# A change to a kernel

A Trainium2 kernel in raw Bass. Each change is traced through the code before it is run; then its result is given, and at the end why.

## The inputs

The reference program's inputs, by name, type and shape:

~~~text
x: float32 [3125, 256]
src: int32 [103125]
dst: int32 [103125]
L0_gnn_Wq: float32 [256, 256]
L0_gnn_Wk: float32 [256, 256]
L0_gnn_Wv: float32 [256, 256]
L0_gnn_ln_g: float32 [256]
L0_gnn_ln_b: float32 [256]
L0_gnn_W1: float32 [256, 1024]
L0_gnn_b1: float32 [1024]
L0_gnn_alpha: float32 [1024]
L0_gnn_W2: float32 [1024, 256]
L0_gnn_b2: float32 [256]
L0_mix_Wqkv: float32 [768, 256]
L0_mix_bqkv: float32 [768]
L0_mix_Wproj: float32 [256, 256]
L0_mix_bproj: float32 [256]
L0_mix_temperature: float32 [1, 8, 1, 1]
L0_ffn_Wr: float32 [256, 8]
L0_ffn_br: float32 [8]
L0_ffn_ln_g: float32 [8, 256]
L0_ffn_ln_b: float32 [8, 256]
L0_ffn_W1: float32 [8, 256, 1024]
L0_ffn_b1: float32 [8, 1024]
L0_ffn_W2: float32 [8, 1024, 256]
L0_ffn_b2: float32 [8, 256]
~~~

## The kernel

This version passes the check below. Parts that the changes do not touch are left out, as marked.

~~~python
from contextlib import ExitStack
import numpy as np
import concourse.bass as bass
from concourse import mybir
F32 = mybir.dt.float32
BF16 = mybir.dt.bfloat16
I32 = mybir.dt.int32
ALU = mybir.AluOpType
ACT = mybir.ActivationFunctionType
AX = mybir.AxisListType
ds = bass.ds
N = 3125
F = 256
FC = F // 128
TP = 125
NT = N // TP
U = 5
HG = 4
DG = F // HG
# ... lines 20 to 33 left out
L = 8
NB = -(-EDGES // L)
NBP = -(-NB // 128)
TILES = -(-(NB - 1 + N) // 128)
N_STEPS = TILES + NT - 1
# ... lines 39 to 43 left out
RING = 4
# ... lines 45 to 49 left out
NEX = 8
HID = 4 * F
HB = HID // 128
MT = 128
# ... lines 54 to 60 left out
EPS = 1e-5
# ... lines 62 to 68 left out
    def __init__(self, eng, sem, base=0):
        self.eng, self.sem, self.base, self.n = eng, sem, base, 0
# ... lines 71 to 74 left out
def bcast(ap, *shape):
    return ap.broadcast_to(list(shape))
def over_tiles(eng, body, n=NT, unroll=U):
    rounds = n // unroll
# ... lines 79 to 87 left out
def wait(eng, sem, value):
    if not isinstance(value, int) or value > 0:
        eng.wait_ge(sem, value)
def psum_turn(u, j):
    return u if j == 0 else u - 1
# ... lines 93 to 100 left out
        for sem in self.held:
            self.nc.gpsimd.sem_clear(sem)
            self.nc.release_semaphore(sem)
    def sb(self, name, shape, dt=F32):
        return self.stack.enter_context(self.nc.sbuf_tensor(name, list(shape), dt))
    def ps(self, name, shape, dt=F32):
        return self.stack.enter_context(self.nc.psum_tensor(name, list(shape), dt))
    def sem(self, name):
        self.held.append(self.nc.alloc_semaphore(name))
        return self.held[-1]
# ... lines 111 to 125 left out
def stage_project(nc, a, t):
    R = 3
    PARTS = (0, 2, 5, 10, 15, 20, NT)
    GROUPS = (0, 2, 5, 15, NT)
    NBX = NBP + 1
    x = t.mix
    with Memory(nc) as s:
        mean, rstd = s.sb("mean", [TP, NT]), s.sb("rstd", [TP, NT])
        wqkv = s.sb("wqkv", [128, FC, 3 * F])
        wst, wpst = s.sb("wst", [128, 6, F]), s.sb("wpst", [128, FC, F])
        st, var = s.sb("st", [TP, NT, 6]), s.sb("var", [TP, NT])
        std, tmp = s.sb("std", [TP, NT]), s.sb("tmp", [TP, 5, NT])
# ... lines 138 to 140 left out
        high, low = (s.sb(n, [128, NBX * L], I32) for n in ("high", "low"))
# ... lines 142 to 151 left out
        count, count_w = s.sb("count", [1, N_STEPS]), s.sb("count_w", [NT, N_STEPS])
        win_end, win_id = s.sb("win_end", [NT, 1]), s.sb("win_id", [NT, 1])
        before, last_tile = s.sb("before", [NT, TILES]), s.sb("last_tile", [NT, 3])
# ... lines 155 to 162 left out
        x_in, c_in, g_in, w_in = s.sems("x_in", len(PARTS) - 1), s.sem("c_in"), s.sem("g_in"), s.sem("w_in")
        edge_in, small_in = s.sem("edge_in"), s.sem("small_in")
        stats_done, var_ready, std_ready, rstd_ready = (s.sem(n) for n in ("stats_done0", "var_ready", "std_ready", "rstd_ready"))
        xn_ready, turned, xnT_ready, kv_made, kv_ready, q_made, q_ready = (
            s.sem("p_" + n) for n in ("xn", "turned", "xnT", "kv_made", "kv", "q_made", "q"))
# ... lines 168 to 175 left out
        block = s.block()
# ... lines 177 to 185 left out
        def _(sp):
# ... lines 187 to 193 left out
            C = NBP * L
# ... lines 195 to 233 left out
        def _(pool):
            pool.memset(zero[:, :], 0.0)
            pool.memset(tail[:, 0:2 * T3C], 0.0)
            pool.memset(tail[:, 2 * T3C:].bitcast(F32), 20000.0).then_inc(fills_ready, 1)
            pool.memset(t.mix.slv_acc[:, :, :, :], 0.0)
            for coef in (t.mix.coef_v, t.mix.coef_n):
                pool.memset(coef[:, :, :, :, :], 0.0)
# ... lines 241 to 391 left out
        def _(act):
# ... lines 393 to 395 left out
            def root(g):
                at = slice(GROUPS[g], GROUPS[g + 1])
                act.wait_ge(var_ready, g + 1)
                act.activation(std[:, at], var[:, at], ACT.Sqrt).then_inc(std_ready, 1)
# ... lines 400 to 404 left out
            def keep_late(i):
                what, b, c = banks[i]
                act.wait_ge(late_turned, i + 1)
                if what == "mix":
                    to, src = t.w_late[:, b, c * 384:(c + 1) * 384], late_ps[:, 0:384]
                else:
                    to, src = t.wproj[:, b, :], late_ps[:, 0:F]
                act.activation(to, src, ACT.Copy).then_inc(late_kept, 1)
            def load_late(u):
# ... lines 414 to 417 left out
                elif u == 5:
                    act.dma_start(t.late_bias[:, 0:2 * F], a["L0_mix_bqkv"][F:3 * F].partition_broadcast(TP)).then_inc(w_in, 16)
                    act.dma_start(t.late_bias[:, 2 * F:3 * F], a["L0_mix_bqkv"][0:F].partition_broadcast(TP)).then_inc(w_in, 16)
                elif u == 6:
                    act.dma_start(t.identb[:, :], a["c_identb"]).then_inc(w_in, 16)
                    act.dma_start(x.pair3[:, :], a["c_pair3"]).then_inc(x.c_in, 16)
                elif u == 7:
                    act.dma_start(x.pair4[:, :], a["c_pair4"]).then_inc(x.c_in, 16)
                    act.dma_start(x.pairT[:, :, :], a["c_pairT"]).then_inc(x.c_in, 16)
# ... lines 427 to 432 stand in the diff
            root(0)
            for u in range(NT):
                load_late(u)
                act.wait_ge(turned, u + 1)
                act.activation(t.xnT[:, u, :], turn_ps[u % 2][:, :, :].rearrange("p k n -> p (k n)"), ACT.Copy).then_inc(xnT_ready, 1)
                if u == 0:
                    root(1)
# ... lines 440 to 450 left out
        def _(pe):
            def turn(u):
                pe.wait_ge(xn_ready, u + 1)
                wait(pe, xnT_ready, u - 1)
                for k in range(FC):
                    last = pe.transpose(turn_ps[u % 2][:, k, :], xn_t[u % R][0:TP, k * 128:(k + 1) * 128], t.ident[0:TP, 0:TP])
                last.then_inc(turned, 1)
# ... lines 458 to 499 left out
        self.arrived, self.src, self.grow, self.factor, self.turn_ps = arrived, src, grow, factor, turn_ps
# ... lines 501 to 571 left out
def stage_edges_and_mix(nc, a, t):
    x = t.mix
    with Memory(nc) as s:
# ... lines 575 to 602 left out
        biased = spare(TP, F)
# ... lines 604 to 633 left out
        y_ps, norm_ps = ([b[:, at:at + FC * TP].rearrange("p (k n) -> p k n", k=FC) for b in y_banks] for at in (0, FC * TP))
# ... lines 635 to 640 left out
        q_ready, q_read, reduced, scored, top_ready, less_ready, exp_ready, val_ready, act_val_ready, folded, folding, sum_ready, part_ready, carrier = (
            s.sem("e_" + n) for n in ("q", "q_read", "reduced", "scored", "top", "less", "exp", "val", "act_val", "folded", "folding", "sum", "part", "carrier"))
        level_split, level_in = s.sem("level_split"), s.sem("level_in")
        c_in, x_in, added, iotas = x.c_in, s.sems("q_x_in", 2), s.sem("added"), s.sem("iotas")
        late_ready, late_read = s.sem("late_ready"), s.sem("late_read")
        ksq_ready, v1_ready, kf_ready, kphi_ready, g_ready, g_kept, g_turned, g_read, slv_ready, slv_read, fixed = (
            s.sem("k_" + n) for n in ("sq", "v1", "f", "phi", "g", "g_kept", "g_turned", "g_read", "slv", "slv_read", "fixed"))
        rs_ready, m_half, m_ready, c_order, coef_ready = (s.sem(n) for n in ("rs_ready", "m_half", "m_ready", "coef_order", "coef_ready"))
        qT_ready, qf_ready, qphi_ready, y_summed, log_ready, inv_ready, y_ready, out_ready, biased_ready = (
            s.sem("q_" + n) for n in ("T2", "f", "phi", "sum", "log", "inv", "y", "out", "biased"))
# ... lines 651 to 655 left out
        block = s.block()
# ... lines 657 to 695 left out
        def _(dve):
# ... lines 697 to 730 left out
            def weigh(n):
                dve.wait_ge(w_ready, n + 1)
                dve.tensor_tensor(val[n % 2][:, :, :, 0:DG],
                                  ring[:, n % RING, 0:L // 2, F:2 * F].rearrange("p s (h d) -> p s h d", h=HG),
                                  bcast(w_ps[n % 2].unsqueeze(3), 128, L // 2, HG, DG), ALU.mult).then_inc(val_ready, 1)
# ... lines 736 to 840 left out
            def onto_x(u):
                dve.wait_ge(x_in[u % 2], 16 * (u // 2 + 1))
                dve.wait_ge(biased_ready, u + 1)
                dve.tensor_tensor(t.x_all[:, u, :], x_tile[u % 2], biased, ALU.add).then_inc(added, 1)
# ... lines 845 to 877 left out
            dve.memset(one_col[:, 1:2], 1.0 / N).then_inc(iotas, 1)
            dve.memset(t.nneg[:, 0:1], 1.0).then_inc(iotas, 1)
# ... lines 880 to 895 stand in the diff
                if now:
                    times_q(n, 0)
# ... lines 898 to 932 left out
        def _(act):
# ... lines 934 to 943 left out
            def exps(n):
# ... lines 945 to 949 left out
                act.activation(act_val[n % 2][:, :, DG, :], less[n % 2][:, L // 2:, :].rearrange("p s h -> p h s"), ACT.Exp,
                               scale=1.0 / float(F) ** 0.5).then_inc(exp_ready, 1)
# ... lines 952 to 996 left out
            def invert(u):
                act.wait_ge(y_summed, u + 1)
                wait(act, y_ready, u)
                for to, of in ((slice(0, 64), slice(64, 128)), (slice(64, 128), slice(0, 64))):
                    act.activation(inv[to, :, :], norm_ps[u % 2][of, :, :], ACT.Ln).then_inc(log_ready, 1)
                act.wait_ge(log_ready, 2 * u + 2)
                act.activation(inv[:, :, :], inv[:, :, :], ACT.Exp, scale=-1.0).then_inc(inv_ready, 1)
# ... lines 1004 to 1112 left out
            def turn(u):
                wait(pe, biased_ready, u - 1)
                for b in range(FC):
                    pe.transpose(qT_ps[:, b, :], q_.unit[u % 2][:, b * 128:(b + 1) * 128], t.ident[0:TP, 0:TP])
                q_.pe_turn(pe, u, t.identb).then_inc(q_.turned, 1)
# ... lines 1118 to 1192 left out
def stage_merge(nc, a, t):
# ... lines 1194 to 1197 left out
    with Memory(nc) as s:
# ... lines 1199 to 1232 left out
        block = s.block()
        @block.sync
        def _(sp):
            f = t.ffn
            for n in range(MR):
                if n % RUN == 0:
                    tile = six(t.step_g, n // RUN, mybir.EngineType.SP, TILES - 1)
# ... lines 1240 to 1245 stand in the diff
                            (f.w2, a["L0_gnn_W2"].rearrange("(k p) n -> p k n", p=128)),
                            (f.wr, a["L0_ffn_Wr"].rearrange("(k p) n -> p k n", p=128))):
                sp.dma_start(ap[:, :, :], src).then_inc(f.w_in, 16)
# ... lines 1249 to 1311 left out
        def _(pool):
            pool.memset(t.ffn.zeros[:, :], 0.0).then_inc(t.ffn.zeros_ready, 1)
            pool.wait_ge(w_ready, 1)
            for n in range(N_STEPS):
                pool.wait_ge(load_in[n % MR], 16 * (n // MR + 1))
                wait(pool, step_ready, n - 2)
                pool.tensor_tensor(scaled[n % 3][:, :].rearrange("p (h d) -> p h d", h=HG),
                                   loaded[:, n % MR, :].rearrange("p (h d) -> p h d", h=HG),
                                   bcast(weights[:, n, :].unsqueeze(2), 128, HG, DG + 1), ALU.mult).then_inc(scaled_ready, 1)
        @block.vector
        def _(dve):
# ... lines 1323 to 1365 left out
            dve.scalar_tensor_tensor(run[:, :, :].rearrange("t h p -> t (h p)"), run[:, :, :].rearrange("t h p -> t (h p)"), -1e20,
                                     m[:, :, :].rearrange("t h p -> t (h p)"), ALU.max, ALU.subtract).then_inc(less_ready, 1)
            dve.tensor_copy(local[:, :], local_ps).then_inc(local_ready, 1)
            dve.wait_ge(cleared, 1)
            for b in range(N_STEPS // RUN):
                window = six(t.step_w, b, mybir.EngineType.DVE, NT - 1)
                for n in range(b * RUN, (b + 1) * RUN):
                    dve.wait_ge(step_ready, n + 1)
# ... lines 1374 to 1400 stand in the diff
    f.zeros_ready, f.zero_out = m.sem("zeros_ready"), m.sem("zero_out")
    return f
def stage_graph_ffn(nc, a, t):
    with Memory(nc) as s:
# ... lines 1405 to 1439 stand in the diff
            sp.dma_start(r.keep[:, :], a["c_keep"][0, :].partition_broadcast(TP)).then_inc(r.c_in, 16)
            sp.dma_start(r.tri[:, :], a["c_tri"]).then_inc(r.c_in, 16)
            sp.dma_start(r.tile_at[:, :], a["c_tile_at"]).then_inc(r.c_in, 16)
            sp.dma_start(r.node[:, :], a["c_win_node"]).then_inc(r.c_in, 16)
            sp.dma_start(r.unused[:, :], a["c_unused"]).then_inc(r.c_in, 16)
            lo = NEX * HB
            sp.dma_start(r.tab_in[0:lo, :], a["L0_ffn_b1"].rearrange("e (b p) -> (e b) p", p=128)).then_inc(r.c_in, 16)
            sp.dma_start(r.tab_in[lo:lo + NEX * FC, :], a["L0_ffn_ln_g"].rearrange("e (k p) -> (e k) p", p=128)).then_inc(r.c_in, 16)
            sp.dma_start(r.tab_in[lo + NEX * FC:, :], a["L0_ffn_ln_b"].rearrange("e (k p) -> (e k) p", p=128)).then_inc(r.c_in, 16)
            for u in range(NT):
                sp.wait_ge(x_ready, u + 1)
                sp.dma_start(t.x_sum[1 + u * TP:1 + (u + 1) * TP, :], t.x_all[:, u, :]).then_inc(t.sum_out, 16)
# ... lines 1452 to 1655 stand in the diff
    r.tile_at, r.unused = m.sb("tile_at", [1, NMT]), m.sb("unused", [128, 1])
    r.tab_in = m.sb("tab_in", [NEX * HB + 2 * NEX * FC, 128])
    r.c_in = m.sem("r_c_in")
    return r
def stage_experts(nc, a, t, out):
    with Memory(nc) as m:
        tile_ex = m.sb("tile_ex", [1, NMT], I32)
        table = m.sb("ex_table", [128, NEX, SW])
        w1 = m.sb("e_w1_all", [128, NEX, FC, HID])
        w2 = m.sb("e_w2_all", [128, NEX, HB, F])
        w_in, b2_in = m.sems("e_w_in", NEX), m.sem("e_b2_in")
# ... lines 1667 to 1672 left out
        with Memory(nc) as s:
            keep, tri, node, tile_at, unused, tab_in = t.route.keep, t.route.tri, t.route.node, t.route.tile_at, t.route.unused, t.route.tab_in
            c_in = t.route.c_in
            top, first = s.sb("top", [TP, NT, NEX]), s.sb("first", [TP, NT])
# ... lines 1677 to 1680 left out
            diff, p2, den = s.sb("diff", [TP, NT]), s.sb("p2", [TP, NT]), s.sb("r_den", [TP, NT])
            tot, upto, at = s.sb("tot", [TP, NEX, NT]), s.sb("upto", [TP, NEX, NT]), s.sb("at", [TP, NEX, NT])
            size, size_i = s.sb("size", [TP, 4, NEX]), s.sb("size_i", [TP, 2, NEX], I32)
# ... lines 1684 to 1697 left out
            dve_order, picked, counted, diff_ready, p2_ready, tab_turned = (
# ... lines 1699 to 1703 left out
            block = s.block()
            @block.sync
            def _(sp):
                sp.wait_ge(t.sum_out, NT * 16)
                sp.wait_ge(t.rows_out, NT * 16)
                for ex in range(RES):
                    load_weights(sp, ex)
                    if ex == 0:
                        sp.dma_start(table[:, :, HB + 2 * FC:], a["L0_ffn_b2"].partition_broadcast(128)).then_inc(b2_in, 16)
# ... lines 1713 to 1745 left out
            def _(dve):
                order = Order(dve, dve_order)
                L = t.logits
# ... lines 1749 to 1827 left out
        with Memory(nc) as s:
# ... lines 1829 to 1903 left out
                def body(n, j, i):
                    if within(n + 2, NMT):
                        prepare(*later(n, j, i, 2))
                    wait(dve, y_out, (n - 1) * 16)
                    wait(dve, y_weighted, n)
                    dve.wait_ge(y_ready, n + 1)
                    dve.tensor_tensor(y[:, :], y_ps[j % 2][:, 0:F], small[j][:, HB + 2 * FC:SW], ALU.add).then_inc(y_read, 1)
                    dve.wait_ge(y_read, n + 1)
                    dve.tensor_scalar(yw[j % 2][:, :], y[:, :], share[:, n, :], None, ALU.mult).then_inc(y_weighted, 1)
# ... lines 1913 to 1917 left out
            def _(act):
                act.preload_act_table(ACT.Gelu)
                def second(n, j, i):
                    ex = act.value_load(tile_ex[0:1, ds(n, 1)], min_val=0, max_val=NEX - 1)
                    act.wait_ge(w_have, ex + 1)
                    wait(act, y_ready, n - 1)
                    act.activation(now2[j % 2][:, :, :].rearrange("p b f -> p (b f)"), w2[:, ex, :, :].rearrange("p b f -> p (b f)"),
                                   ACT.Copy).then_inc(now2_ready, 1)
# ... lines 1926 to 1933 left out
                def body(n, j, i):
                    if within(n + 1, NMT):
                        gelus(*later(n, j, i, 1))
                    if within(n + 2, NMT):
                        second(*later(n, j, i, 2))
# ... lines 1939 to 1943 left out
            def _(pe):
                def turn(n, j, i):
                    pe.wait_ge(x_in[j], i * 16 + 16)
                    for k in range(FC):
                        mm = pe.transpose(turn_ps[j % 2][:, k, :], xr[j][:, k * 128:(k + 1) * 128], t.ident[:, :])
                    mm.then_inc(turned, 1)
                def hidden(n, j, i):
# ... lines 1951 to 1958 left out
                def body(n, j, i):
# ... lines 1960 to 1974 left out
def mix_memory(m):
# ... lines 1976 to 1981 left out
    x.coef_v, x.coef_n = (m.sb(n, [128, 2, 2, HM // 2, DM]) for n in ("coef_v", "coef_n"))
    x.g_norm = m.sb("g_norm", [PB, HM, NPB, DM])
# ... lines 1984 to 1990 stand in the diff
def load_blocks(sp, t, n):
    to, loaded = t.mix.blocks[n % (AHEAD + 1)], t.mix.blocks_in[n % (AHEAD + 1)]
    first = load_step(sp, t.first_block, n, NB - 1)
    sp.dma_start(to[1:128, :], t.t3[ds(first, 127), :]).then_inc(loaded, 16)
    sp.dma_start(to[0:1, :], t.t3[ds(first + T3R, 1), :]).then_inc(loaded, 16)
def build(nc, a, out):
    def dram(name, shape, dt=F32):
        return nc.dram_tensor(name, shape, dt, kind="Internal").ap()
# ... lines 1999 to 2005 left out
        t.ident, t.identb = m.sb("ident", [128, 128]), m.sb("identb", [128, 128], BF16)
        t.ones, t.iota, t.pcol = m.sb("ones", [128, 128]), m.sb("iota", [128, 128]), m.sb("pcol", [128, 1])
        t.logits = m.sb("logits", [TP, NT, NEX])
        t.rows_out, t.sum_out = m.sem("rows_out"), m.sem("sum_out")
        t.route = route_memory(m)
# ... lines 2011 to 2029 left out
            t.work = e.sb("work", [128, HB * TP + U * F])
            t.acc = e.sb("acc", [TP, NT, HG * (DG + 1)])
# ... lines 2032 to 2046 left out
    low = pair.astype(mybir.dt.np(BF16))
# ... lines 2048 to 2076 left out
~~~

## The check

Each version is built for the chip and then run in the instruction-level simulator with its race detector on. The run must end, and the outputs must be finite and agree with the reference within bounds. A version can fail by a data race, a semaphore race, a deadlock, NaN or inf, wrong values, a read of memory that it has not written, or a refusal by the build. The simulator fills memory that was never written with NaN and refuses most reads of bytes that still belong to an earlier tile.

## Change 1, to the kernel above

~~~diff
--- before.py
+++ after.py
@@ -427,6 +427,7 @@
                 elif u == 8:
                     act.dma_start(x.q_factor[:, :], a["L0_mix_temperature"][0, :, 0, 0].partition_broadcast(TP)).then_inc(x.c_in, 16)
                     act.dma_start(x.proj_bias[:, :], a["L0_mix_bproj"].partition_broadcast(TP)).then_inc(x.c_in, 16)
+                    act.dma_start(x.gnn_beta[:, :], a["L0_gnn_ln_b"].partition_broadcast(TP)).then_inc(x.c_in, 16)
                 elif u == 9:
                     for i in range(3):
                         act.dma_start(x.level_own[4 * i:4 * i + 4, :], a["c_ident"][0:4, 0:4]).then_inc(x.c_in, 16)
@@ -880,16 +881,17 @@
             dve.memset(t.nneg[:, TILES + 1:], 1.0).then_inc(iotas, 1)
             dve.memset(off_by[:, 0, :], 1.0).then_inc(iotas, 1)
             dve.tensor_scalar(off_by[:, 1, :], t.iota[0:1, :], -1.0, None, ALU.mult).then_inc(iotas, 1)
-            dve.wait_ge(c_in, 8 * 16)
+            dve.wait_ge(c_in, 9 * 16)
             dve.tensor_scalar(less_place[:, :], t.iota[:, 0:TILES], -128.0, t.pcol[:, :], ALU.mult, ALU.subtract).then_inc(places, 1)
             for n in range(AHEAD + 1):
                 compare(n)
             dve.tensor_copy(x.level_at[:, :].rearrange("p (j n) -> p j n", j=4), bcast(x.level_own[:, :].unsqueeze(2), 12, 4, TP)
                             ).then_inc(fixed, 1)
             dve.tensor_scalar(x.q_factor[:, :], x.q_factor[:, :], SCALE * SCALE, None, ALU.mult).then_inc(fixed, 1)
+            dve.tensor_tensor(x.proj_bias[:, :], x.proj_bias[:, :], x.gnn_beta[:, :], ALU.add).then_inc(fixed, 1)
             for kind in range(2):
                 late(0, kind)
-            dve.wait_ge(fixed, 2)
+            dve.wait_ge(fixed, 3)
             for n in range(TILES + 1):
                 now, old = n < TILES, n > 0
                 mix(n, 0, 0)
@@ -1240,6 +1242,7 @@
                 load_rows(sp, n, tile[n % RUN])
             sp.dma_start(f.cols_in[0:HB, :], a["L0_gnn_b1"].rearrange("(b p) -> b p", p=128)).then_inc(f.small_in, 16)
             sp.dma_start(f.cols_in[HB:2 * HB, :], a["L0_gnn_alpha"].rearrange("(b p) -> b p", p=128)).then_inc(f.small_in, 16)
+            sp.dma_start(f.cols_in[2 * HB:, :], a["L0_gnn_b2"].rearrange("(k p) -> k p", p=128)).then_inc(f.small_in, 16)
             for ap, name in ((f.gamma, "L0_gnn_ln_g"), (f.beta, "L0_gnn_ln_b"), (f.b2, "L0_gnn_b2"), (f.br, "L0_ffn_br")):
                 sp.dma_start(ap[:, :], a[name].partition_broadcast(TP)).then_inc(f.small_in, 16)
             for ap, src in ((f.w1, a["L0_gnn_W1"].rearrange("(k p) n -> p k n", p=128)),
@@ -1374,27 +1377,31 @@
                     wait(dve, step_read, n)
                     at = t.acc[:, window[n % RUN], :]
                     dve.tensor_tensor(at, at, step_ps[n % 3][:, 0:FD], ALU.add).then_inc(step_read, 1)
-def over_pipeline(eng, body):
-    def rounds(i):
-        for j in range(U):
-            def at(d, i=i, j=j):
-                k = j + d
-                tile = i * U + k
-                return (tile, k % U, i + k // U) if not isinstance(tile, int) or 0 <= tile < NT else None
-            body(at)
-    rounds(-1)
-    rounds(0)
-    with eng.Fori(1, NT // U - 1) as i:
-        rounds(i)
-    rounds(NT // U - 1)
-    rounds(NT // U)
+GROUPS = (1, 2, 4, 4, 4, 4, 3, 2, 1)
+MOST = max(GROUPS)
+def group_of(u):
+    at = 0
+    for g, size in enumerate(GROUPS):
+        if u < at + size:
+            return g, u - at, at
+        at += size
+def turned_at(slot):
+    if slot < 0:
+        return [0] if slot == -1 else []
+    if slot >= NT:
+        return []
+    g, i, at = group_of(slot)
+    if g + 1 == len(GROUPS):
+        return []
+    size, first = GROUPS[g + 1], at + GROUPS[g]
+    return list(range(first + i * size // GROUPS[g], first + (i + 1) * size // GROUPS[g]))
 def ffn_memory(m, t):
     f = Shared()
     spare = t.ring[:, :, :, :].rearrange("p r s f -> p (r s f)").rearrange("p (s j f) -> p s j f", j=4, f=F)
     f.w1 = spare[:, 8:10, :, :].rearrange("p s j f -> p (s j f)").rearrange("p (k n) -> p k n", k=FC)
     f.w2 = spare[:, 10:12, :, :].rearrange("p s j f -> p (s j) f")
     f.zeros = spare[:, 12:14, :, :].rearrange("p s j f -> p (s j f)")[:, 0:F]
-    f.cols_in = m.sb("g_cols_in", [2 * HB, 128])
+    f.cols_in = m.sb("g_cols_in", [2 * HB + FC, 128])
     f.gamma, f.beta, f.b2 = m.sb("gamma", [TP, F]), m.sb("beta", [TP, F]), m.sb("g_b2", [TP, F])
     f.wr, f.br = m.sb("wr", [128, FC, NEX]), m.sb("br", [TP, NEX])
     f.small_in, f.w_in, f.xn_in = m.sem("g_small_in"), m.sem("g_w_in"), m.sem("g_xn_in")
@@ -1405,35 +1412,41 @@
         spare = t.ring[:, :, :, :].rearrange("p r s f -> p (r s f)").rearrange("p (s j f) -> p s j f", j=4, f=F)
         f = t.ffn
         w1, w2, cols_in, gamma, beta, b2, wr, br = f.w1, f.w2, f.cols_in, f.gamma, f.beta, f.b2, f.wr, f.br
-        cols = s.sb("g_cols", [128, 2, HB])
-        eps = s.sb("eps", [TP, 1])
-        def slots(name, shape):
-            return [s.sb(f"{name}{j}", shape) for j in range(U)]
-        z = slots("z", [TP, F])
-        s1 = [t.work[0:TP, HB * TP + j * F:HB * TP + (j + 1) * F] for j in range(U)]
-        s0 = [spare[0:TP, 14, i, :] for i in range(4)] + [spare[0:TP, 13, 2, :]]
-        r1 = [spare[0:TP, 15, i, :] for i in range(4)] + [spare[0:TP, 13, 3, :]]
-        hid = [spare[:, i, :, :].rearrange("p j f -> p (j f)")[:, 0:HB * TP].rearrange("p (b n) -> p b n", b=HB) for i in range(U)]
-        branch = [spare[0:TP, U + i // 4, i % 4, :] for i in range(U)]
-        scaled1, plus, scaled2 = (spare[0:TP, U + 1, i, :] for i in (1, 2, 3))
-        fin = spare[0:TP, U + 2, 0, :]
-        r1T, zT = (spare[:, U + 2, i, 0:FC * TP].rearrange("p (k n) -> p k n", k=FC) for i in (1, 2))
-        low = t.work[:, 0:HB * TP].rearrange("p (b n) -> p b n", b=HB)
-        den = slots("den", [TP, 2, HG])
+        cols = s.sb("g_cols", [128, 2 * HB + FC])
+        slope = cols[:, HB:2 * HB]
+        side, side_bias, less_b2 = s.sb("g_side", [128, HB]), s.sb("g_side_bias", [128, HB]), s.sb("g_less_b2", [128, FC])
+        beta_b2, eps = s.sb("g_beta_b2", [TP, F]), s.sb("eps", [TP, 1])
+        def slots(name, shape, n):
+            return [s.sb(f"{name}{j}", shape) for j in range(n)]
+        FRONT, KEPT, BACK = 4, 12, 5
+        branch, s0, z, zT = (slots(n, w, k) for n, w, k in (("g_branch", [TP, F], FRONT), ("g_s0_", [TP, F], FRONT), ("z", [TP, F], BACK),
+                                                            ("g_zT", [128, FC, TP], 2)))
+        den = slots("den", [TP, 2, HG], 6)
+        s1 = [t.work[0:TP, HB * TP + j * F:HB * TP + (j + 1) * F] for j in range(BACK)]
+        r1 = [spare[0:TP, 13 + i // 4, i % 4, :] for i in range(KEPT)]
+        hid = [spare[:, 4 * i:4 * i + 4, :, :].rearrange("p s j f -> p (s j f)")[:, 0:HB * MOST * TP].rearrange("p (b n) -> p b n", b=HB)
+               for i in range(2)]
+        r1T = slots("r1T", [128, FC, MOST * TP], 2)
+        scaled1, scaled2 = s.sb("g_scaled1", [TP, F]), s.sb("g_scaled2", [TP, F])
         STATS = range(4)
-        st, mv, std, rstd = ([slots(f"{n}{b}", [TP, w]) for b in STATS] for n, w in (("st", 6), ("mv", 2), ("std", 1), ("rstd", 1)))
+        st, mv, std, rstd = ([slots(f"{n}{b}", [TP, w], BACK) for b in STATS] for n, w in (("st", 6), ("mv", 2), ("std", 1), ("rstd", 1)))
+        var_z = slots("var_z", [TP, 1], BACK)
+        h_ps = [s.ps(f"hid_ps{i}", [128, 512]) for i in range(3)]
+        y_ps = [s.ps(f"gy_ps{i}", [TP, 512]) for i in range(2)]
         r1_ps, z_ps = s.ps("r1_ps", [128, FC, TP]), s.ps("z_ps", [128, FC, TP])
-        hid_ps = [s.ps(f"hid_ps{i}", [128, 2, 512]) for i in range(2)]
-        y_ps, logit_ps = s.ps("gy_ps", [TP, F]), s.ps("logit_ps", [TP, NEX])
-        cols_turned, cols_ready, carrier = s.sem("g_cols_turned"), s.sem("g_cols_ready"), s.sem("g_carrier")
-        den_max, den_inv, weighted, s0_ready, scaled1_ready, r1_ready, low_ready, act_ready, plus_ready, s1_ready = (
-            s.sem("g_" + n) for n in ("den_max", "den_inv", "weighted", "s0", "scaled1", "r1", "low", "act", "plus", "s1"))
-        scaled2_ready, fin_ready, x_ready, z_ready, xn_ready, logit_read = (
-            s.sem("g_" + n) for n in ("scaled2", "fin", "x", "z", "xn", "logit_read"))
+        logit_ps = s.ps("logit_ps", [TP, NEX])
+        cols_turned, cols_ready, sides, w2_ready, carrier = (
+            s.sem("g_" + n) for n in ("cols_turned", "cols_ready", "sides", "w2_ready", "carrier"))
+        den_max, den_inv, weighted, s0_ready, scaled1_ready, r1_ready, leaked, s1_ready = (
+            s.sem("g_" + n) for n in ("den_max", "den_inv", "weighted", "s0", "scaled1", "r1", "leaked", "s1"))
+        scaled2_ready, x_ready, z_ready, xn_ready, logit_read = (
+            s.sem("g_" + n) for n in ("scaled2", "x", "z", "xn", "logit_read"))
         counted, var_ready, std_ready, rstd_ready = (s.sems("g_" + n, 4) for n in ("counted", "var", "std", "rstd"))
         r1_turned, r1T_ready, h_ready, biased, y_ready, z_turned, zT_ready, logit_ready = (
             s.sem("g_" + n) for n in ("r1_turned", "r1T", "h", "biased", "y", "z_turned", "zT", "logit"))
         block = s.block()
+        def opens(slot):
+            return 0 <= slot < NT and group_of(slot)[1] == 0
         @block.sync
         def _(sp):
             r = t.route
@@ -1452,204 +1465,263 @@
                 sp.wait_ge(xn_ready, u + 1)
                 sp.dma_start(t.rows[u * TP:(u + 1) * TP, :], t.xn_all[:, u, :]).then_inc(t.rows_out, 16)
             sp.wait_ge(f.zero_out, 16)
+        @block.gpsimd
+        def _(pool):
+            pool.wait_ge(sides, 2)
+            pool.wait_ge(f.w_in, 3 * 16)
+            pool.tensor_tensor(w2[:, :, :], w2[:, :, :], bcast(side[:, :].unsqueeze(2), 128, HB, F), ALU.mult).then_inc(w2_ready, 1)
         @block.vector
         def _(dve):
-            def count(b, tile, src, ready):
-                u, j, _ = tile
+            def count(b, u, src, ready):
                 dve.wait_ge(ready, u + 1)
-                dve.bn_stats(st[b][j][:, :], src).then_inc(counted[b], 1)
-            def join(b, tile):
-                u, j, _ = tile
+                dve.bn_stats(st[b][u % BACK][:, :], src).then_inc(counted[b], 1)
+            def join(b, u):
                 dve.wait_ge(counted[b], u + 1)
                 dve.sem_inc(carrier, 1)
-                dve.bn_aggr(mv[b][j][:, :], st[b][j][:, :]).then_inc(var_ready[b], 1)
-            def invert(b, tile):
-                u, j, _ = tile
+                dve.bn_aggr(mv[b][u % BACK][:, :], st[b][u % BACK][:, :]).then_inc(var_ready[b], 1)
+            def invert(b, u):
                 dve.wait_ge(std_ready[b], u + 1)
-                dve.reciprocal(rstd[b][j][:, :], std[b][j][:, :]).then_inc(rstd_ready[b], 1)
-            def body(at):
-                norm, end, ffn, make, route = at(2), at(-2), at(0), at(-4), at(-5)
-                after, weigh, residual, join_x = at(-1), at(5), at(3), at(-3)
-                if ffn:
-                    u, j, _ = ffn
-                    dve.wait_ge(biased, u + 1)
-                    dve.scalar_tensor_tensor(low[:, :, :], hid[j][:, :, :], 0.0, bcast(cols[:, 1, :].unsqueeze(2), 128, HB, TP),
-                                             ALU.min, ALU.mult).then_inc(low_ready, 1)
-                if make:
-                    invert(2, make)
-                if route:
-                    invert(3, route)
-                if ffn:
-                    u, j, _ = ffn
-                    dve.wait_ge(low_ready, u + 1)
-                    dve.scalar_tensor_tensor(hid[j][:, :, :], hid[j][:, :, :], 0.0, low[:, :, :], ALU.max, ALU.add
-                                             ).then_inc(act_ready, 1)
-                if make:
-                    u, j, _ = make
-                    dve.wait_ge(rstd_ready[2], u + 1)
-                    dve.tensor_scalar(z[j][:, :], t.x_all[:, u, :], mv[2][j][:, 0:1], rstd[2][j][:, :], ALU.subtract,
-                                      ALU.mult).then_inc(z_ready, 1)
-                if route:
-                    u, j, _ = route
-                    dve.wait_ge(rstd_ready[3], u + 1)
-                    dve.tensor_scalar(t.xn_all[:, u, :], z[j][:, :], mv[3][j][:, 0:1], rstd[3][j][:, :], ALU.subtract,
-                                      ALU.mult).then_inc(xn_ready, 1)
-                if norm:
-                    u, j, _ = norm
-                    invert(0, norm)
-                    dve.scalar_tensor_tensor(scaled1[:, :], s0[j][:, :], mv[0][j][:, 0:1], gamma[:, :], ALU.subtract,
-                                             ALU.mult).then_inc(scaled1_ready, 1)
-                if end:
-                    u, j, _ = end
-                    invert(1, end)
-                    dve.scalar_tensor_tensor(scaled2[:, :], s1[j][:, :], mv[1][j][:, 0:1], gamma[:, :], ALU.subtract,
-                                             ALU.mult).then_inc(scaled2_ready, 1)
-                if norm:
-                    u, j, _ = norm
-                    dve.wait_ge(rstd_ready[0], u + 1)
-                    dve.wait_ge(scaled1_ready, u + 1)
-                    dve.scalar_tensor_tensor(r1[j][:, :], scaled1[:, :], rstd[0][j][:, :], beta[:, :], ALU.mult,
-                                             ALU.add).then_inc(r1_ready, 1)
-                if end:
-                    u, j, _ = end
-                    dve.wait_ge(rstd_ready[1], u + 1)
-                    dve.wait_ge(scaled2_ready, u + 1)
-                    dve.scalar_tensor_tensor(fin[:, :], scaled2[:, :], rstd[1][j][:, :], beta[:, :], ALU.mult,
-                                             ALU.add).then_inc(fin_ready, 1)
-                if after:
-                    u, j, _ = after
-                    dve.wait_ge(y_ready, u + 1)
-                    dve.tensor_tensor(plus[:, :], y_ps[:, :], b2[:, :], ALU.add).then_inc(plus_ready, 1)
-                if end:
-                    u, j, _ = end
-                    dve.wait_ge(fin_ready, u + 1)
-                    dve.tensor_tensor(t.x_all[:, u, :], t.x_all[:, u, :], fin[:, :], ALU.add).then_inc(x_ready, 1)
-                if make:
-                    count(3, make, z[make[1]][:, :], z_ready)
-                if after:
-                    u, j, _ = after
-                    dve.wait_ge(plus_ready, u + 1)
-                    dve.tensor_tensor(s1[j][:, :], plus[:, :], r1[j][:, :], ALU.add).then_inc(s1_ready, 1)
-                if make:
-                    join(3, make)
-                if weigh:
-                    u, j, _ = weigh
-                    dve.tensor_scalar(den[j][:, 0, :], t.acc[:, u, :].rearrange("p (h d) -> p h d", h=HG)[:, :, DG], 1e-30, None, ALU.max).then_inc(den_max, 1)
-                if after:
-                    count(1, after, s1[after[1]][:, :], s1_ready)
-                if weigh:
-                    u, j, _ = weigh
-                    dve.wait_ge(den_max, u + 1)
-                    dve.reciprocal(den[j][:, 1, :], den[j][:, 0, :]).then_inc(den_inv, 1)
-                if after:
-                    join(1, after)
-                if join_x:
-                    u, j, _ = join_x
-                    dve.wait_ge(x_ready, u + 1)
-                    dve.sem_inc(carrier, 1)
-                    dve.bn_stats(st[2][j][:, :], t.x_all[:, u, :]).then_inc(counted[2], 1)
-                if residual:
-                    u, j, i = residual
-                    dve.wait_ge(weighted, u + 1)
-                    dve.tensor_tensor(s0[j][:, :], branch[j][:, :], t.xn_all[:, u, :], ALU.add).then_inc(s0_ready, 1)
-                if join_x:
-                    join(2, join_x)
-                if residual:
-                    count(0, residual, s0[residual[1]][:, :], s0_ready)
-                if route:
-                    u, j, _ = route
-                    dve.wait_ge(logit_ready, u + 1)
-                    dve.tensor_tensor(t.logits[:, u, :], logit_ps[:, :], br[:, :], ALU.add).then_inc(logit_read, 1)
-                if residual:
-                    join(0, residual)
-            dve.wait_ge(f.small_in, 6 * 16)
+                dve.reciprocal(rstd[b][u % BACK][:, :], std[b][u % BACK][:, :]).then_inc(rstd_ready[b], 1)
+            def weigh(u):
+                dve.tensor_scalar(den[u % 6][:, 0, :], t.acc[:, u, :].rearrange("p (h d) -> p h d", h=HG)[:, :, DG], 1e-30, None,
+                                  ALU.max).then_inc(den_max, 1)
+                dve.wait_ge(den_max, u + 1)
+                dve.reciprocal(den[u % 6][:, 1, :], den[u % 6][:, 0, :]).then_inc(den_inv, 1)
+            def residual(u):
+                dve.wait_ge(weighted, u + 1)
+                dve.tensor_tensor(s0[u % FRONT][:, :], branch[u % FRONT][:, :], t.xn_all[:, u, :], ALU.add).then_inc(s0_ready, 1)
+                count(0, u, s0[u % FRONT][:, :], s0_ready)
+                join(0, u)
+            def norm(u):
+                dve.wait_ge(std_ready[0], u + 1)
+                dve.scalar_tensor_tensor(scaled1[:, :], s0[u % FRONT][:, :], mv[0][u % BACK][:, 0:1], gamma[:, :], ALU.subtract,
+                                         ALU.mult).then_inc(scaled1_ready, 1)
+                invert(0, u)
+                dve.wait_ge(rstd_ready[0], u + 1)
+                dve.wait_ge(scaled1_ready, u + 1)
+                dve.scalar_tensor_tensor(r1[u % KEPT], scaled1[:, :], rstd[0][u % BACK][:, :], beta_b2[:, :], ALU.mult,
+                                         ALU.add).then_inc(r1_ready, 1)
+            def leak(slot, b):
+                g, _, at = group_of(slot)
+                cols_ = slice(0, GROUPS[g] * TP)
+                dve.wait_ge(biased, g * HB + b + 1)
+                dve.scalar_tensor_tensor(hid[g % 2][:, b, cols_], hid[g % 2][:, b, cols_], slope[:, b:b + 1], hid[g % 2][:, b, cols_],
+                                         ALU.mult, ALU.max).then_inc(leaked, 1)
+            def after(u):
+                dve.wait_ge(y_ready, u + 1)
+                dve.tensor_tensor(s1[u % BACK], y_ps[u % 2][:, 0:F], r1[u % KEPT], ALU.add).then_inc(s1_ready, 1)
+            def centre(u):
+                dve.wait_ge(s1_ready, u + 1)
+                dve.scalar_tensor_tensor(scaled2[:, :], s1[u % BACK], mv[1][u % BACK][:, 0:1], gamma[:, :], ALU.subtract,
+                                         ALU.mult).then_inc(scaled2_ready, 1)
+            def onto_x(u):
+                dve.wait_ge(rstd_ready[1], u + 1)
+                dve.wait_ge(scaled2_ready, u + 1)
+                dve.scalar_tensor_tensor(t.x_all[:, u, :], scaled2[:, :], rstd[1][u % BACK][:, :], t.x_all[:, u, :], ALU.mult,
+                                         ALU.add).then_inc(x_ready, 1)
+            def make(u):
+                dve.wait_ge(rstd_ready[2], u + 1)
+                dve.tensor_scalar(z[u % BACK][:, :], t.x_all[:, u, :], mv[2][u % BACK][:, 0:1], rstd[2][u % BACK][:, :], ALU.subtract,
+                                  ALU.mult).then_inc(z_ready, 1)
+            def spread_of_z(u):
+                dve.scalar_tensor_tensor(var_z[u % BACK][:, :], rstd[2][u % BACK][:, :], rstd[2][u % BACK][:, :], mv[2][u % BACK][:, 1:2],
+                                         ALU.mult, ALU.mult).then_inc(var_ready[3], 1)
+            def route(u):
+                dve.wait_ge(rstd_ready[3], u + 1)
+                dve.tensor_scalar(t.xn_all[:, u, :], z[u % BACK][:, :], rstd[3][u % BACK][:, :], None, ALU.mult).then_inc(xn_ready, 1)
+            def keep_logits(u):
+                dve.wait_ge(logit_ready, u + 1)
+                dve.tensor_tensor(t.logits[:, u, :], logit_ps[:, :], br[:, :], ALU.add).then_inc(logit_read, 1)
+            def tile(u):
+                return 0 <= u < NT
+            def slot(n):
+                first = opens(n)
+                if tile(n - 2):
+                    invert(1, n - 2)
+                if tile(n - 1):
+                    after(n - 1)
+                if tile(n - 2):
+                    centre(n - 2)
+                if tile(n - 1):
+                    count(1, n - 1, s1[(n - 1) % BACK], s1_ready)
+                if tile(n - 2):
+                    onto_x(n - 2)
+                if tile(n - 1):
+                    join(1, n - 1)
+                if first:
+                    leak(n, 0)
+                if tile(n - 3):
+                    invert(2, n - 3)
+                if tile(n - 2):
+                    count(2, n - 2, t.x_all[:, n - 2, :], x_ready)
+                if tile(n - 3):
+                    make(n - 3)
+                    spread_of_z(n - 3)
+                if first:
+                    leak(n, 1)
+                if tile(n - 4):
+                    invert(3, n - 4)
+                if tile(n - 2):
+                    join(2, n - 2)
+                if tile(n - 4):
+                    route(n - 4)
+                if first:
+                    leak(n, 2)
+                if tile(n - 5):
+                    keep_logits(n - 5)
+                for u in turned_at(n + 1):
+                    norm(u)
+                if first:
+                    leak(n, 3)
+                for u in turned_at(n + 2):
+                    residual(u)
+                if first:
+                    leak(n, 4)
+                for u in turned_at(n + 3):
+                    weigh(u)
+                if first:
+                    leak(n, 5)
+                    leak(n, 6)
+                    leak(n, 7)
+            dve.wait_ge(f.small_in, 7 * 16)
+            dve.memset(eps[:, :], EPS)
+            dve.tensor_tensor(beta_b2[:, :], beta[:, :], b2[:, :], ALU.add).then_inc(sides, 1)
+            dve.wait_ge(cols_turned, 1)
+            dve.tensor_copy(cols[:, :], z_ps[:, 0, 0:2 * HB + FC]).then_inc(cols_ready, 1)
+            dve.wait_ge(cols_ready, 1)
+            dve.tensor_scalar(side[:, :], slope, 1.0, 2.0, ALU.is_le, ALU.mult).then_inc(cols_ready, 1)
+            dve.tensor_scalar(less_b2[:, :], cols[:, 2 * HB:], -1.0, None, ALU.mult).then_inc(cols_ready, 1)
+            dve.wait_ge(cols_ready, 3)
+            dve.tensor_scalar(side[:, :], side[:, :], -1.0, None, ALU.add).then_inc(sides, 1)
+            dve.wait_ge(sides, 2)
+            dve.tensor_tensor(side_bias[:, :], side[:, :], cols[:, 0:HB], ALU.mult).then_inc(sides, 1)
             dve.wait_ge(f.xn_in, 2 * U * 16)
-            dve.memset(eps[:, :], EPS)
-            dve.wait_ge(cols_turned, 1)
-            dve.tensor_copy(cols[:, :, :], z_ps[:, 0, 0:2 * HB].rearrange("p (c b) -> p c b", c=2)).then_inc(cols_ready, 1)
-            dve.wait_ge(cols_ready, 1)
-            over_pipeline(dve, body)
+            for n in range(-4, NT + 5):
+                slot(n)
         @block.scalar
         def _(act):
             act.preload_act_table(ACT.Sqrt)
-            def root(b, tile):
-                if tile:
-                    u, j, _ = tile
+            def root(b, u):
+                if 0 <= u < NT:
                     act.wait_ge(var_ready[b], u + 1)
-                    act.activation(std[b][j][:, :], mv[b][j][:, 1:2], ACT.Sqrt, bias=eps[:, :]).then_inc(std_ready[b], 1)
-            def body(at):
-                if at(-5):
-                    u, j, _ = at(-5)
-                    act.wait_ge(z_turned, u + 1)
-                    act.activation(zT[:, :, :], z_ps[:, :, :], ACT.Copy).then_inc(zT_ready, 1)
-                if at(4):
-                    u, j, _ = at(4)
-                    act.wait_ge(den_inv, u + 1)
-                    for h in range(HG):
-                        one = act.activation(branch[j][:, h * DG:(h + 1) * DG], t.acc[:, u, h * (DG + 1):h * (DG + 1) + DG], ACT.Copy,
-                                             scale=den[j][:, 1, h:h + 1])
-                    one.then_inc(weighted, 1)
-                if at(1):
-                    u, j, i = at(1)
-                    act.wait_ge(h_ready, u + 1)
-                    for b in range(HB):
-                        one = act.activation(hid[j][:, b, :], hid_ps[j % 2][:, b // 4, (b % 4) * TP:(b % 4 + 1) * TP],
-                                             ACT.Identity, bias=cols[:, 0, b:b + 1])
-                    one.then_inc(biased, 1)
-                if at(2):
-                    u, j, _ = at(2)
-                    act.wait_ge(r1_turned, u + 1)
-                    act.activation(r1T[:, :, :], r1_ps[:, :, :], ACT.Copy).then_inc(r1T_ready, 1)
-                root(3, at(-4))
-                root(1, at(-1))
-                root(2, at(-3))
-                root(0, at(3))
-            over_pipeline(act, body)
+                    var = var_z[u % BACK][:, :] if b == 3 else mv[b][u % BACK][:, 1:2]
+                    act.activation(std[b][u % BACK][:, :], var, ACT.Sqrt, bias=eps[:, :]).then_inc(std_ready[b], 1)
+            def weigh(u):
+                act.wait_ge(den_inv, u + 1)
+                wait(act, s0_ready, u - FRONT + 1)
+                for h in range(HG):
+                    one = act.activation(branch[u % FRONT][:, h * DG:(h + 1) * DG], t.acc[:, u, h * (DG + 1):h * (DG + 1) + DG], ACT.Copy,
+                                         scale=den[u % 6][:, 1, h:h + 1])
+                one.then_inc(weighted, 1)
+            def bias(slot, b):
+                g, _, at = group_of(slot)
+                cols_ = slice(0, GROUPS[g] * TP)
+                act.wait_ge(h_ready, g * HB + b + 1)
+                if b == 0:
+                    wait(act, y_ready, at - GROUPS[g - 1] if g else 0)
+                act.activation(hid[g % 2][:, b, cols_], h_ps[(g * HB + b) % 3][:, cols_], ACT.Identity, bias=side_bias[:, b:b + 1],
+                               scale=side[:, b:b + 1]).then_inc(biased, 1)
+            def keep_r1(u):
+                g, i, at = group_of(u)
+                act.wait_ge(r1_turned, u + 1)
+                wait(act, h_ready, (g - 1) * HB)
+                for k in range(FC):
+                    one = act.activation(r1T[g % 2][:, k, i * TP:(i + 1) * TP], r1_ps[:, k, :], ACT.Identity, bias=less_b2[:, k:k + 1])
+                one.then_inc(r1T_ready, 1)
+            def keep_z(u):
+                act.wait_ge(z_turned, u + 1)
+                act.activation(zT[u % 2][:, :, :], z_ps[:, :, :], ACT.Copy).then_inc(zT_ready, 1)
+            act.wait_ge(sides, 3)
+            for n in range(-4, NT + 5):
+                first, turned = opens(n), turned_at(n)
+                if first:
+                    bias(n, 0)
+                    bias(n, 1)
+                root(1, n - 1)
+                if first:
+                    bias(n, 2)
+                root(2, n - 2)
+                if first:
+                    bias(n, 3)
+                for u in turned[0:1]:
+                    keep_r1(u)
+                root(3, n - 3)
+                if first:
+                    bias(n, 4)
+                for u in turned_at(n + 2):
+                    weigh(u)
+                if first:
+                    bias(n, 5)
+                    bias(n, 6)
+                    bias(n, 7)
+                if 0 <= n - 4 < NT:
+                    keep_z(n - 4)
+                for u in turned[1:2]:
+                    keep_r1(u)
+                for u in turned_at(n + 2):
+                    root(0, u)
         @block.tensor
         def _(pe):
-            pe.wait_ge(f.small_in, 6 * 16)
-            pe.transpose(z_ps[:, 0, 0:2 * HB], cols_in[:, :], t.ident[0:2 * HB, 0:2 * HB]).then_inc(cols_turned, 1)
+            pe.wait_ge(f.small_in, 7 * 16)
+            pe.transpose(z_ps[:, 0, 0:2 * HB + FC], cols_in[:, :], t.ident[0:2 * HB + FC, 0:2 * HB + FC]).then_inc(cols_turned, 1)
             pe.wait_ge(cols_ready, 1)
             pe.wait_ge(f.w_in, 3 * 16)
-            def body(at):
-                if at(-5):
-                    u, j, _ = at(-5)
-                    pe.wait_ge(z_ready, u + 1)
-                    wait(pe, zT_ready, u)
-                    for k in range(FC):
-                        mm = pe.transpose(z_ps[:, k, :], z[j][:, k * 128:(k + 1) * 128], t.ident[0:TP, 0:TP])
-                    mm.then_inc(z_turned, 1)
-                if at(1):
-                    u, j, _ = at(1)
-                    pe.wait_ge(r1T_ready, u + 1)
-                    wait(pe, biased, psum_turn(u, j))
-                    for b in range(HB):
-                        for k in range(FC):
-                            mm = pe.matmul(hid_ps[j % 2][:, b // 4, (b % 4) * TP:(b % 4 + 1) * TP], w1[:, k, b * 128:(b + 1) * 128],
-                                           r1T[:, k, :], start=(k == 0), stop=(k == FC - 1))
-                    mm.then_inc(h_ready, 1)
-                if at(-5):
-                    u, j, _ = at(-5)
-                    pe.wait_ge(zT_ready, u + 1)
-                    wait(pe, logit_read, u)
-                    for k in range(FC):
-                        mm = pe.matmul(logit_ps[:, :], zT[:, k, :], wr[:, k, :], start=(k == 0), stop=(k == FC - 1))
-                    mm.then_inc(logit_ready, 1)
-                if at(2):
-                    u, j, _ = at(2)
-                    pe.wait_ge(r1_ready, u + 1)
-                    wait(pe, r1T_ready, u)
-                    for k in range(FC):
-                        mm = pe.transpose(r1_ps[:, k, :], r1[j][:, k * 128:(k + 1) * 128], t.ident[0:TP, 0:TP])
-                    mm.then_inc(r1_turned, 1)
-                if at(0):
-                    u, j, _ = at(0)
-                    pe.wait_ge(act_ready, u + 1)
-                    wait(pe, plus_ready, u)
-                    for b in range(HB):
-                        mm = pe.matmul(y_ps[:, :], hid[j][:, b, :], w2[:, b, :], start=(b == 0), stop=(b == HB - 1))
-                    mm.then_inc(y_ready, 1)
-            over_pipeline(pe, body)
+            def turn(u):
+                pe.wait_ge(r1_ready, u + 1)
+                wait(pe, r1T_ready, u)
+                for k in range(FC):
+                    mm = pe.transpose(r1_ps[:, k, :], r1[u % KEPT][:, k * 128:(k + 1) * 128], t.ident[0:TP, 0:TP])
+                mm.then_inc(r1_turned, 1)
+            def hidden(slot, b):
+                g, _, at = group_of(slot)
+                cols_ = slice(0, GROUPS[g] * TP)
+                if b == 0:
+                    pe.wait_ge(r1T_ready, at + GROUPS[g])
+                wait(pe, biased, g * HB + b - 2)
+                for k in range(FC):
+                    mm = pe.matmul(h_ps[(g * HB + b) % 3][:, cols_], w1[:, k, b * 128:(b + 1) * 128], r1T[g % 2][:, k, cols_],
+                                   start=(k == 0), stop=(k == FC - 1))
+                mm.then_inc(h_ready, 1)
+            def second(u):
+                g, i, at = group_of(u)
+                wait(pe, s1_ready, u - 1)
+                if u == 0:
+                    pe.wait_ge(w2_ready, 1)
+                for b in range(HB):
+                    if i == 0:
+                        pe.wait_ge(leaked, g * HB + b + 1)
+                    mm = pe.matmul(y_ps[u % 2][:, 0:F], hid[g % 2][:, b, i * TP:(i + 1) * TP], w2[:, b, :], start=(b == 0), stop=(b == HB - 1))
+                mm.then_inc(y_ready, 1)
+            def turn_z(u):
+                pe.wait_ge(z_ready, u + 1)
+                wait(pe, zT_ready, u)
+                for k in range(FC):
+                    mm = pe.transpose(z_ps[:, k, :], z[u % BACK][:, k * 128:(k + 1) * 128], t.ident[0:TP, 0:TP])
+                mm.then_inc(z_turned, 1)
+            def logits(u):
+                pe.wait_ge(zT_ready, u + 1)
+                wait(pe, logit_read, u)
+                for k in range(FC):
+                    mm = pe.matmul(logit_ps[:, :], zT[u % 2][:, k, :], wr[:, k, :], start=(k == 0), stop=(k == FC - 1))
+                mm.then_inc(logit_ready, 1)
+            for n in range(-1, NT + 4):
+                first, turned = opens(n), turned_at(n)
+                if first:
+                    for b in range(4):
+                        hidden(n, b)
+                for u in turned[0:1]:
+                    turn(u)
+                if first:
+                    for b in range(4, HB):
+                        hidden(n, b)
+                if 0 <= n - 4 < NT:
+                    turn_z(n - 4)
+                if 0 <= n < NT:
+                    second(n)
+                if 0 <= n - 4 < NT:
+                    logits(n - 4)
+                for u in turned[1:2]:
+                    turn(u)
 def route_memory(m):
     r = Shared()
     r.keep, r.tri, r.node = m.sb("keep", [TP, NEX * NT]), m.sb("tri", [TP, TP]), m.sb("node", [TP, NT])
@@ -1984,7 +2056,7 @@
     x.level_own = m.sb("level_own", [12, 4])
     x.level_at, x.level_3 = m.sb("level_at", [12, 4 * TP], BF16), m.sb("level_3", [12, 128], BF16)
     x.k_factor, x.q_factor = m.sb("k_factor", [TP, HM]), m.sb("q_factor", [TP, HM])
-    x.proj_bias = m.sb("proj_bias", [TP, F])
+    x.proj_bias, x.gnn_beta = m.sb("proj_bias", [TP, F]), m.sb("gnn_beta", [TP, F])
     x.blocks = [m.sb(f"blocks{i}", [128, T3W], BF16) for i in range(AHEAD + 1)]
     x.blocks_in, x.c_in = m.sems("blocks_in", AHEAD + 1), m.sem("mixc_in")
     return x
~~~

### Trace

1. Hunks in order.
- Act in stage_project: one more DMA, `x.gnn_beta`, on `x.c_in`.
- Edge stage dve: wait 8*16 becomes 9*16; `proj_bias += gnn_beta` increments `fixed`; wait 2 becomes 3.
- Merge sp: `cols_in[2*HB:]` gets b2 as rows, one more `small_in`.
- `over_pipeline` gives way to `GROUPS`, `group_of`, `turned_at`; `cols_in` becomes [18,128].
- The FFN stage is rewritten: grouped hid, 3 `h_ps`, 2 `y_ps`, r1_ps, z_ps, logit_ps; pool scales `w2`.
- `gnn_beta` [TP,F] is allocated in mix_memory.

2. c_in. The new DMA adds 16, and the wait rises from 128 to 144. The total must be exact, since any DMA can finish late. The printed increments are pair3, pair4, pairT, q_factor, proj_bias and three level_own, which makes 8, so gnn_beta is 9. Agreement.

3. `fixed`: is there a reader of proj_bias or another wait on `fixed` elsewhere? The three increments are level_at, q_factor and proj_bias; dve waits 3. Other engines' waits on `fixed` are left out. A wait of 2 elsewhere would still be met by two of three dve increments, in queue order on a strict FIFO engine. The reader of proj_bias (biased_ready) is not printed; it comes in the later mix loop, after dve's wait of 3. Not decidable beyond that.

4. Algebra of the beta move. Old: x += scaled2*rstd + beta. New: `onto_x` omits beta, while x already holds beta through proj_bias. x = x_tile + biased in onto_x of the edge stage, with biased carrying proj_bias. Does the route stage's xn_all use x_all early? It is the graph branch's residual `t.xn_all`, made from project's normalisation of the input. `x_tile` there is loaded from the input, so the sum is the same. Consistent.

5. Leaky identity: old = max(h,0)+slope*min(h,0). New: side = 2*(slope<=1)-1, hid = side*h+side*b = ±h, then max(slope*hid, hid). For slope<=1, max(slope*h,h) is PReLU. For slope>1 with v=-h, max(-slope*h,-h) is -h for h>0 and -slope*h for h<0, so -PReLU; `w2` is multiplied by side, which restores the sign. The layout side[p,b] matches w2[p,b,:]. Right.

6. b2: r1 = ...+beta_b2 = true r1 + b2; s1 = y + r1 + b2. r1T subtracts b2 through `less_b2[:,k]` on the transposed features, from cols columns 16 and 17. Right. `spread_of_z` = rstd^2*var, the variance of z; z's mean is about 0, so route drops the mean. Right within rounding.

7. Set-up semaphores. small_in: cols_in three, plus gamma, beta, b2, br, equals 7; waits 7*16. `sides`: beta_b2 (1), side final (2), side_bias (3), all dve, in order. Pool waits 2 and f.w_in 48. side is read by pool after its final value is signalled. cols_ready goes 1,2,3 and dve waits 3 before the in-place side update. side_bias waits sides 2. act waits 3, which covers eps only if eps precedes in dve completion; eps's memset has no increment of its own but is followed by many completed dve instructions on one FIFO queue. less_b2 came before cols_ready 3, so it is covered. beta_b2's read in norm: dve itself waited sides 2.

8. z_ps as the cols buffer: [128, FC, TP], columns 0..17 of plane 0. pe's first turn_z is after cols_ready 1. The transpose of 18 rows uses ident 18x18. Legal. PSUM banks: 3 + 2 + r1_ps, z_ps, logit_ps = 8, each at most 2 KiB. Exactly full. h_ps takes 4*125=500 columns of 512.

9. GROUPS sums: 1+2+4+4+4+4+3+2+1=25. Starts 0,1,3,7,11,15,19,22,24. turned_at(-1)=[0]; slot 0 gives [1,2]; slots 1,2 (group 1 to size 4) give [3,4],[5,6]; slots 3..6 give 7..10; 15..18 with size 3 give i*3//4 = 0,0,1,2,3, so [], [19],[20],[21]; 19..21 with size 2: 0,0,1,2, so [], [22],[23]; 22,23 with size 1: [], [24]. Every tile once, in order, with at most two per slot, so `turned[0:1]` and `[1:2]` cover all.

10. dve lead-in. Slot range starts at -4: turned_at(n+3) at n=-4 is [0], so weigh(0). n=-3: residual(0), weigh(1,2). n=-2: norm(0), residual(1,2), weigh(3,4). n=-1: norm(1,2), residual(3,4), weigh(5,6). Act at n=-3: turned_at(-1): weigh(0), root(0,0). At n=-2: weigh(1),(2). n=-1: weigh 3,4; pe n=-1: turn(0). Act n=-1: keep_r1(0).

11. Does act's slot order deadlock against dve? dve slot -2 norm(0) needs std_ready[0] 1, act slot -3 root(0,0), needing dve residual(0) at slot -3, needing act weigh(0) at slot -3, before root. Good. dve slot -2 residual(1) needs weighted 2, act slot -2. Act weigh(4) at slot -1 needs s0_ready ≥1: done. Act slot -1 first does keep_r1(0): needs turn(0), needs norm(0) at dve slot -2. Good. dve slot -1 norm(1) needs root(0,1) at act slot -2 after weigh(2), which needs den_inv 3 from dve slot -3. Good. Middle: act weigh(5),(6) at slot 0 wait s0_ready 2,3, dve slot -1 residual at the latest: residual(1,2) at slot -2. Good.

12. Slot 0: pe hidden(0,0..3) needs r1T_ready 1; hidden(0,3) needs biased 1. pe then turn(1): r1 from dve slot -1. hidden 4..7 need biased 2..5. Act slot 0: bias 0,1, root(1,-1) skipped, bias 2,3, then keep_r1(1), then bias 4. turn(1) sits after hidden 3 in pe; hidden 3 needs biased 1. Good. turn(2) after second(0); act keep_r1(2) after bias 7. second(0) needs leaked 8, dve slot 0. dve leaks 0..2 then norm(3), norm(4), needing std_ready[0] from act slot 0-1: root(0,3) at act slot -1. Good. leak 4 then weigh; act weigh(5) at slot 0 after bias 4 needs den_inv 6: dve slot -1. Good.

13. root positions: dve slot n invert(1,n-2) needs std from act slot n-1 root(1,n-2), needing join(1,n-2) in dve slot n-1. invert(2,n-3) needs root(2,n-3) at act slot n-1, with join(2) in dve slot n-1 after leak 1. act root(2) at slot n-1 sits before bias 3, and dve's join(2,n-3) before leak 2: leaks 0,1 need bias 0,1. Good. root(1,n-1) at act slot n sits after bias 0,1; dve join(1,n-1) before leak 0, after after(n-1) needing second(n-1) of pe slot n-1. Good. root(3,n-3) is before bias 4; spread_of_z(n-3) is before leak 1. invert(3,n-4) uses act slot n-1. Good.

14. pe slot n: turn_z(n-4) needs z_ready n-3, make in dve slot n-1. logits(n-4) needs keep_z(n-4) in act slot n, after bias 5..7. bias 5..7 need hidden, issued earlier in pe. keep_logits(n-5) is in the next dve slot. But leaks: dve slot n leaks all before second(n). Does pe hidden(b) in slot n wait on dve? On r1T, and through `biased`, since act's roots before the later biases wait on dve. r1T for the new group's last tile comes from keep_r1 in act slot n-1, turn in pe slot n-1. Good. Second's wait s1_ready u-1: after(u-2). Good.

15. Reuse. h_ps third slot: hidden(b) waits biased g*8+b-2, so the use three back has been read. hid[g%2]: bias b==0 waits y_ready at-GROUPS[g-1], all tiles up to group g-2. Since bias 1..7 follow it on the same queue, good. r1T[g%2]: keep_r1 waits h_ready (g-1)*8, all hidden of group g-2. Good. zT: keep_z(u) overwrites zT[u%2] used by logits(u-2); z_turned u+1 is incremented by pe transposes issued after logits(u-1), and matmuls complete in program order. z_ps reuse has wait zT_ready u. r1[u%KEPT]: norm(u) overwrites tile u-12, read by after(u-12) in dve and turn. norm(u) runs at slot≥u-6ish; after(u-12) ran at slot u-11. Ordered by dve's later wait on s1_ready; the turn's r1T was consumed long before.

16. Does dve see the r1 read by pe and s0 reads as ordered? Branch[u%4]: act waits s0_ready u-3, residual(u-4) done. den[u%6]: dve weigh(u) overwrites tile u-6, read by act weigh(u-6); dve waited weighted≥u-5 only by residual order: at slot -1 weigh(6) follows residual(4), weighted 5. At slot 0, turned_at(3)=[7]: weigh(7) after residual(5),(6). Good. s0[u%4]: residual(u) overwrites tile u-4, which norm must have read: slot -1, residual(4) after norm(0); slot 0, turned_at(2)=[5,6] after norm(3),(4). Good. mv[0][u%5]: residual(6) overwrites mv for tile 1, read by norm(1). Good. Same-dve WAR has no semaphore, but norm's r1 for tile u-4 depends on scaled1, whose semaphore dve waited. std[0] too.

17. Same-engine RAW: centre reads mv[1] after invert's std_ready. invert reads std made after var. onto_x waits scaled2 and rstd. scaled1 WAR: norm(u+1) writes scaled1 while r1 op of tile u reads it. scaled2 likewise in the next slot. These are in-order same-engine WARs. spread_of_z reads rstd after make's wait. route reads z waited on earlier. s1, z BACK=5: make(u) overwrites z of u-5, read by turn_z(u-5) in pe; make(n-3) at slot n, route(n-8) long before; keep_logits(n-9) done at slot n-4, keep_logits(n-8) at n-3, which waits logit_ready. Ordered. mv[2][u%5] is read by act root of u-5, seen through invert.

18. Spare use: r1 occupies blocks 13..15, hid 0..7 with HB*500=4000 of 4096. w1 8:10, w2 10:12, zeros 12:14. Do `zeros` and r1 clash? zeros is `[:, 0:F]` of 12:14, i.e. block 12 only. r1 at 13 onward. No clash. Old s0 also used 13,2. Does the in-place hid write at 0..7 meet anything still in use? Merge ended. t.xn_all read before route's overwrite: residual(u) at slot well before route(u).

19. Space. Added per partition: gnn_beta 1024 B; branch, s0 8 x 1024; zT 2000; r1T 2x4000=8000; scaled1, scaled2 2048; beta_b2 1024; small items about 300. z existed at 5 KiB. Growth about 22 KiB; the total cannot be formed, as most sizes are left out.

20. New operands: pool tensor_tensor on SBUF is legal. leak's scalar is a [128,1] pointer, inputs from SBUF start 0. `y_ps[...]` with r1: one PSUM input. logits likewise. `side` by `is_le` then mult is F32. In-place hid is exact-overlap. Pool's w2 with f.w_in 48: pe's own waits cover w1, wr. w2_ready gates second(0); a matmul before that does not read w2.

21. End: pe runs to NT+3=28: logits(24). dve keep_logits(24) at n=29, the last of range(-4,30). act keep_z(24) at 28. xn_in wait 2*U*16 retained for xn_all. pool zero of `zeros` unaffected.

22. Forecast: no printed fault. The riskiest access is the double-buffered hid overwrite, closed by `wait(act, y_ready, at - GROUPS[g - 1] if g else 0)`. Remaining risk lies in unseen space and unseen waits on `fixed`. The forecast is a pass.

Verdict before the run: it passes the check (chance of passing: 70 in 100).

### Result

The version failed with a data race.

~~~text
RaceCondition: Single-core race (core 0)
WRITE(g_scaled1) without proper synchronization with prior op READ(g_scaled1) which is DVE instruction #2655, but this WRITE is only synchronized with DVE instructions through #2654.
Prior Instruction I-34978 : DVE TensorScalarPtr wait:S[g_scaled1]>=2 out=[dt.float32@g_ring_set+13568:[[16384, 125], [1, 256]]] in=[dt.float32@g_scaled1_set:[[256, 125], [1, 256]], dt.float32@rstd01_set:[[1, 125], [1, 1]], dt.float32@g_beta_b2_set:[[256, 125], [1, 256]]] op0=AluOpType.mult reverse0=False op1=AluOpType.add reverse1=False apply_transpose=False is_tensor_scalar_addr=False is_scalar_tensor_tensor=True is_tensor_tensor_scan=False negate_second_output=False  update:S[g_r1]++1
Current Instruction I-34980 : DVE TensorScalarPtr wait:S[g_std0]>=3 out=[dt.float32@g_scaled1_set:[[256, 125], [1, 256]]] in=[dt.float32@g_s0_2_set:[[256, 125], [1, 256]], dt.float32@mv02_set:[[2, 125], [1, 1]], dt.float32@gamma_set:[[256, 125], [1, 256]]] op0=AluOpType.subtract reverse0=False op1=AluOpType.mult reverse1=False apply_transpose=False is_tensor_scalar_addr=False is_scalar_tensor_tensor=True is_tensor_tensor_scan=False negate_second_output=False  update:S[g_scaled1]++1
~~~

## Trying a fix

The current instruction waits for `g_std0` >= 3, so it is `norm(2)` writing `scaled1`. The prior one waits for `g_scaled1` >= 2 and writes the ring at 13568 = 13*1024 + 256, which is `r1[1]`: the last operation of `norm(1)`, DVE #2655, still reading `scaled1`. `turned_at(0)` is `[1, 2]`, so `for u in turned_at(n + 1): norm(u)` runs both back to back in slot -1. Nothing there waits on `r1_ready`, and the synchronisation ends at #2654. Step 17 saw this pair but passed it as in order. The grouped loop set it off. `norm` needs a wait for `r1_ready` of the previous tile before its first write. `scaled2` needs none: `count(2, ...)` waits on `x_ready` between `onto_x` and the next `centre`.

~~~diff
--- before.py
+++ after.py
@@ -1495,4 +1495,5 @@
             def norm(u):
                 dve.wait_ge(std_ready[0], u + 1)
+                wait(dve, r1_ready, u)
                 dve.scalar_tensor_tensor(scaled1[:, :], s0[u % FRONT][:, :], mv[0][u % BACK][:, 0:1], gamma[:, :], ALU.subtract,
                                          ALU.mult).then_inc(scaled1_ready, 1)
~~~

Before `norm(u)` writes `scaled1`, `r1_ready` >= u now proves that the operation for tile u - 1 has finished reading it. That increment comes from an earlier DVE instruction, so the wait can close no cycle, and it adds no space or count. Of the other reused buffers, `den`, `s0`, `mv`, `rstd`, `z`, `s1` and `hid` each have a later wait covering the last reader. What remains is a race or a value error further on that this stop hid. Chance of passing: 86 in 100.

The patched version passed the check.

The run confirms that the added wait clears the reported race and that no second fault was hidden behind it in the simulator; the patched version was not run on a chip. The patch cures the fault: the wait counts exactly the reads that must finish before `scaled1` is written again. No other printed place needs mending.

## Why change 1 failed

The rule that decides the case is the one that the race detector's message shows: program order on DVE alone does not order a write after an earlier read, and a wait or an explicit drain must cover the read before the write.

In the old kernel `scaled1` was also single, but each call of `body` ran the `if norm:` steps for one tile only, followed by self-waits such as `count(0, residual, ...)` on `s0_ready`. Whether a chip is harmed is unclear: the Trainium skill's Vector engine page measures stale same-engine read-after-write on DVE, which does not settle this write-after-read.

The trace in hindsight. Step 17 went wrong. It found the place and closed it with "These are in-order same-engine WARs", assuming that queue order is enough. No increment was traced from the reader to the writer. Step 9 had already found up to two tiles per slot, and step 10 had listed "norm(1,2)" for n=-1. Laying those two calls side by side shows that only `dve.wait_ge(std_ready[0], u + 1)` stands before the write, and that its increment comes from ACT and does not depend on the read. Step 22 then repeated the error: "no printed fault" is false, and the remaining risk was not only in unseen space and unseen waits.

Step 17 also put `scaled2` in the same class, although it is protected. Between slots `scaled1` is covered too: after `norm(0)`, `residual(1)` makes DVE wait on `s0_ready`, raised by a later DVE instruction. Only slots with two `norm` calls are exposed, and the patched version closes them with one wait.

To carry over. When a schedule change calls a routine with a single scratch buffer twice in a row on DVE, look for a wait, between the first call's last read and the second call's write, on an increment that the read or a later DVE compute instruction makes, or that another engine makes after waiting for one of these; the race detector does not accept queue order alone.
